# A change to a kernel

A Trainium2 kernel in Tile for eight cores. Each change is traced through the code before it is run; then its result is given, and at the end why.

## The inputs

From the reference program:

~~~python
kernel_name = 'mk_perceiver_d1_seqx_r2_c2c347'
~~~

The reference program's inputs, by name, type and shape, before any split over the cores:

~~~text
x: bfloat16 [8, 128, 512]
ctx_768: bfloat16 [8, 2048, 384]
L0_xattn_Wq: bfloat16 [512, 512]
L0_xattn_Wk: bfloat16 [384, 512]
L0_xattn_Wv: bfloat16 [384, 512]
L0_xattn_Wo: bfloat16 [512, 512]
L0_xattn_bo: bfloat16 [512]
L0_attn_Wq: bfloat16 [512, 512]
L0_attn_bq: bfloat16 [512]
L0_attn_Wk: bfloat16 [512, 512]
L0_attn_bk: bfloat16 [512]
L0_attn_Wv: bfloat16 [512, 512]
L0_attn_bv: bfloat16 [512]
L0_ffn_w1: bfloat16 [2048, 512]
L0_ffn_b1: bfloat16 [2048]
L0_ffn_w2: bfloat16 [512, 2048]
L0_ffn_b2: bfloat16 [512]
~~~

## The kernel

This version passes the check below.

~~~python
from concourse import mybir
import concourse.bass as bass
from concourse.replica_groups import get_cc_xor_peer_info
BF = mybir.dt.bfloat16
F32 = mybir.dt.float32
F16 = mybir.dt.float16
U16 = mybir.dt.uint16
ALU = mybir.AluOpType
ACTF = mybir.ActivationFunctionType
PSUM = bass.MemoryType.PSUM
ET = mybir.EngineType
EPS = 1e-5
def input_shard_spec():
    a = ("core_a", "core_b", "hbm")
    return {"x": (a, None, None), "ctx_768": (a, None, None)}
def kernel(tc, ins, outs):
    nc = tc.nc
    out = outs[0]
    with tc.tile_pool(name="sb", bufs=1) as sb, tc.tile_pool(name="wk", bufs=2) as wkp, \
            tc.tile_pool(name="ps", bufs=1, space=PSUM) as ps:
        with tc.manual_schedule(engines={ET.PE, ET.Activation, ET.DVE, ET.Pool, ET.SP}):
            mine = body(nc, tc, ins, sb, wkp, ps)
        ends = [sb.tile([128, 7, 256], BF, name=f"ends{a}") for a in range(2)]
        for a in range(2):
            nc.gpsimd.memset(ends[a][:], 0.0)
        with tc.collective(replica_groups=[list(range(8))], shared_outs=[e[:] for e in ends], sems=2) as cc:
            cc.wait_entry_barrier(synchronizes=[e[:] for e in ends])
            for arm in tc.SwitchCoreId([ET.Pool], n=128):
                rank = arm.logical % 8
                if rank == 0:
                    inc = 0
                    for r in range(1, 8):
                        p = get_cc_xor_peer_info(arm.logical + r, r, node_id_4=arm.node_id_4)
                        inc += bin(p.peer_dma_mask).count("1")
                    for a in range(2):
                        cc.wait_inc(cc.sems[a], inc, acquire=[ends[a][:]])
                else:
                    p = get_cc_xor_peer_info(arm.logical, rank, node_id_4=arm.node_id_4)
                    for a in range(2):
                        cc.remote_dma(ends[a][:, rank - 1, :], mine[a][:], remote_sem=cc.sems[a], pid=p.peer_pid,
                                      routing_id=p.peer_routing_id, dma_engine_mask=p.peer_dma_mask)
        for a in range(2):
            nc.scalar.dma_start(out=out[0, :, a * 256:(a + 1) * 256], in_=mine[a][:])
        for a in range(2):
            nc.sync.dma_start(out=out[1:8, :, a * 256:(a + 1) * 256].rearrange("r p f -> p r f"), in_=ends[a][:])
def body(nc, tc, ins, sb, wkp, ps):
    mm = nc.tensor.matmul
    BANK = 2048
    def bank(b, shape, dtype=F32, name="pb"):
        return ps.tile(shape, dtype, name=f"{name}{b}", offset=b * BANK)
    jw = sb.tile([128, 512], BF, name="jw")
    nc.vector.memset(jw[:], 0.0)
    epst = sb.tile([128, 1], F32, name="epst")
    nc.vector.memset(epst[:], EPS)
    dum = sb.tile([128, 1], F32, name="dum")
    nc.scalar.activation(dum[:], epst[:], ACTF.Sqrt)
    sel0 = sb.tile([128, 128], BF, name="sel0")
    nc.vector.memset(sel0[:], 0.0)
    nc.vector.memset(sel0[0:1, :], 1.0)
    sel0k = sb.tile([128, 128], BF, name="sel0k")
    nc.vector.memset(sel0k[:], 0.0)
    nc.vector.memset(sel0k[0:1, :], 65536.0)
    row = {}
    for nm in ("bo", "bv"):
        row[nm] = sb.tile([128, 512], BF, name=nm)
        nc.gpsimd.memset(row[nm][:], 0.0)
    bq16 = sb.tile([128, 512], F16, name="bq16")
    brow = sb.tile([128, 128], BF, name="brow")
    nc.vector.memset(brow[:], 0.0)
    ident = sb.tile([128, 128], BF, name="ident")
    nc.gpsimd.memset(ident[:], 0.0)
    nc.gpsimd.affine_select(out=ident[:], in_=ident[:], pattern=[[-1, 128]], compare_op=ALU.not_equal,
                            fill=1.0, base=0, channel_multiplier=1)
    x = sb.tile([128, 512], BF, name="x")
    ctx0 = [sb.tile([128, 3, 256], BF, name=f"ctx0{c}") for c in range(2)]
    ctxT = [None] + [sb.tile([128, 3, 512], BF, name=f"ctxT{c}") for c in range(1, 4)]
    wk = [sb.tile([128, 3, 256], BF, name=f"wkk{c}") for c in range(2)]
    wv = sb.tile([128, 3, 512], BF, name="wvv")
    wq = sb.tile([128, 4, 512], BF, name="wq")
    cin = ins["ctx_768"][0]
    wkin = ins["L0_xattn_Wk"].rearrange("(k p) n -> p k n", p=128)
    for c in range(2):
        nc.sync.dma_start(out=wk[c][:], in_=wkin[:, :, c * 256:(c + 1) * 256])
        if c == 1:
            nc.sync.dma_start(out=x[:], in_=ins["x"][0])
        nc.sync.dma_start_transpose(out=ctx0[c][:], in_=cin[c * 256:(c + 1) * 256, :])
    nc.sync.dma_start(out=wv[:], in_=ins["L0_xattn_Wv"].rearrange("(k p) n -> p k n", p=128))
    nc.sync.dma_start(out=wq[:], in_=ins["L0_xattn_Wq"].rearrange("(k p) n -> p k n", p=128))
    for c in range(1, 4):
        nc.sync.dma_start_transpose(out=ctxT[c][:], in_=cin[c * 512:(c + 1) * 512, :])
    w2T = [sb.tile([128, 4, 512], BF, name=f"w2T{i}") for i in range(4)]
    for i in range(4):
        nc.sync.dma_start_transpose(out=w2T[i][:], in_=ins["L0_ffn_w2"][:, i * 512:(i + 1) * 512])
    def wload(name, key):
        t = sb.tile([128, 4, 512], BF, name=name)
        nc.sync.dma_start(out=t[:], in_=ins[key].rearrange("(k p) n -> p k n", p=128))
        return t
    b2r = sb.tile([1, 512], BF, name="b2r")
    for t, key in ((row["bo"], "L0_xattn_bo"), (row["bv"], "L0_attn_bv"), (b2r, "L0_ffn_b2")):
        nc.sync.dma_start(out=t[0:1, :], in_=ins[key][:].unsqueeze(0))
    for key, r0, n in (("L0_ffn_b1", 0, 16), ("L0_attn_bq", 16, 4), ("L0_attn_bk", 20, 4)):
        nc.sync.dma_start(out=brow[r0:r0 + n, :], in_=ins[key][:].rearrange("(r f) -> r f", f=128))
    wo = wload("wo", "L0_xattn_Wo")
    aq = wload("aq", "L0_attn_Wq")
    ak = wload("ak", "L0_attn_Wk")
    av = wload("av", "L0_attn_Wv")
    w1T = sb.tile([128, 4, 2048], BF, name="w1T")
    for i in range(4):
        nc.sync.dma_start_transpose(out=w1T[:, :, i * 512:(i + 1) * 512], in_=ins["L0_ffn_w1"][i * 512:(i + 1) * 512, :])
    V = sb.tile([128, 16, 8, 65], BF, name="V")
    nc.gpsimd.memset(V[:, :, :, 64:65], 1.0)
    nc.gpsimd.memset(bq16[:], 0.0)
    maskT = sb.tile([128, 128], BF, name="maskT")
    nc.gpsimd.memset(maskT[:], 0.0)
    nc.gpsimd.affine_select(out=maskT[:], in_=maskT[:], pattern=[[1, 128]], compare_op=ALU.is_ge,
                            fill=-1e30, base=0, channel_multiplier=-1)
    ind = sb.tile([128, 24, 128], BF, name="ind")
    nc.gpsimd.memset(ind[:], 0.0)
    nc.gpsimd.affine_select(out=ind[:], in_=ind[:], pattern=[[-1, 24], [0, 128]], compare_op=ALU.not_equal,
                            fill=1.0, base=0, channel_multiplier=1)
    def warm(n, b, cols=128):
        if n:
            j = bank(b, [128, cols], name="junk")
            for _ in range(n):
                mm(j[:], lhsT=jw[:, 0:128], rhs=jw[:, 0:cols], start=True, stop=True)
    def ln_scale(st):
        mv = wkp.tile([128, 2], F32, name="mv")
        sd = wkp.tile([128, 1], F32, name="sd")
        rs = wkp.tile([128, 1], F32, name="rs")
        nmr = wkp.tile([128, 1], F32, name="nmr")
        nc.vector.bn_aggr(mv[:], st[:])
        nc.scalar.activation(sd[:], mv[:, 1:2], ACTF.Sqrt, bias=epst[:])
        nc.vector.reciprocal(rs[:], sd[:])
        nc.vector.tensor_scalar(nmr[:], mv[:, 0:1], rs[:], -1.0, ALU.mult, ALU.mult)
        return mv, rs, nmr
    def ln_apply(src, sc, dst):
        mv, rs, nmr = sc
        nc.vector.tensor_scalar(dst[0][:], src[0], mv[:, 0:1], rs[:], ALU.subtract, ALU.mult)
        nc.scalar.activation(dst[1][:], src[1], ACTF.Identity, bias=nmr[:], scale=rs[:])
    def transpose2(src, dst, b, copy):
        pt = bank(b, [128, 2, 128], BF, name="pt")
        for k in range(2):
            nc.tensor.transpose(pt[:, k, :], src[:, k * 128:(k + 1) * 128], ident[:])
        copy(dst[:], pt[:])
    def halves(name, shape):
        return [sb.tile(shape, BF, name=f"{name}{h}") for h in range(2)]
    xn = halves("xn", [128, 256])
    xnT = halves("xnT", [128, 2, 128])
    qT = sb.tile([128, 4, 128], BF, name="qT")
    kT = [sb.tile([128, 4, 512], BF, name=f"kT{c}") for c in range(4)]
    warm(6, 0, 512)
    turn = [0]
    def kvbank():
        turn[0] += 1
        return 4 + turn[0] % 2
    def kproj(n):
        c, m = 1 + n // 4, n % 4
        kp = bank(kvbank(), [128, 512], name="pb")
        for k in range(3):
            mm(kp[:], lhsT=wk[m // 2][:, k, (m % 2) * 128:(m % 2 + 1) * 128], rhs=ctxT[c][:, k, :], start=(k == 0), stop=(k == 2))
        nc.vector.tensor_copy(kT[c][:, m, :], kp[:])
    def kproj_first(h, m):
        kp = bank(((2, 3, 4, 5), (0, 1, 6, 7))[h][m], [128, 256], name="kf")
        for k in range(3):
            mm(kp[:], lhsT=wk[m // 2][:, k, (m % 2) * 128:(m % 2 + 1) * 128], rhs=ctx0[h][:, k, :], start=(k == 0), stop=(k == 2))
        (nc.scalar.copy if m % 2 else nc.vector.tensor_copy)(kT[0][:, m, h * 256:(h + 1) * 256], kp[:])
    def simexp(t):
        c, tt = t // 4, t % 4
        sp = ps.tile([128, 2, 4, 128], F32, name=f"sp{t % 2}", offset=(t % 2) * 2 * BANK)
        for m in range(4):
            for par in range(2):
                r = par * 64
                mm(sp[:, par, m, :], lhsT=kT[c][r:r + 64, m, tt * 128:(tt + 1) * 128], rhs=qT[r:r + 64, m, :],
                   start=True, stop=True)
        P = sb.tile([128, 2, 4, 128], BF, name=f"P{t % 4}")
        nc.scalar.activation(P[:], sp[:], ACTF.Exp, scale=0.125)
        return P
    def vproj(t):
        c, tt = t // 4, t % 4
        vp = bank(kvbank(), [128, 512], name="pb")[:].rearrange("p (h d) -> p h d", d=64)
        for k in range(3):
            l = ctxT[c][:, k, tt * 128:(tt + 1) * 128] if c else ctx0[tt // 2][:, k, (tt % 2) * 128:(tt % 2 + 1) * 128]
            mm(vp, lhsT=l, rhs=wv[:, k, :], start=(k == 0), stop=(k == 2))
        if t % 2 and t < 15:
            nc.scalar.copy(V[:, t, :, 0:64], vp)
        else:
            nc.vector.tensor_copy(V[:, t, :, 0:64], vp)
    def attv(t, P):
        for h in range(8):
            mm(O[h // 4][:, h % 4, :], lhsT=P[:, h % 2, h // 2, :], rhs=V[:, t, h, :],
               start=(t == 0 and h % 4 == 0), stop=(t == 15 and h % 4 == 3))
    RC = 1.5 * 2.0 ** 30
    def quant_bits(ap):
        nc.vector.tensor_scalar(ap.bitcast(U16), ap.bitcast(U16), RC, RC, ALU.add, ALU.subtract)
    def quant_ovf(dst, ap):
        nc.vector.tensor_scalar(dst, ap, 65536.0, None, ALU.mult)
    w2q = [t[:].bitcast(F16) for t in w2T]
    def w2_step(i, h, s):
        src = w2T[i][:, 2 * h:2 * h + 2, :]
        dst = w2q[i][:, 2 * h:2 * h + 2, :]
        if s == 0:
            nc.vector.tensor_scalar(dst, src, 2.0 ** -8, None, ALU.mult)
        elif s == 1:
            quant_bits(dst)
        else:
            quant_ovf(dst, dst)
    work = [(i, h, s) for i in range(4) for s in range(3) for h in range(2)]
    for m in range(2):
        kproj_first(0, m)
    st = wkp.tile([128, 6], F32, name="st1")
    mv = wkp.tile([128, 2], F32, name="mv")
    sd = wkp.tile([128, 1], F32, name="sd")
    rs = wkp.tile([128, 1], F32, name="rs")
    nc.vector.bn_stats(st[:], x[:])
    nc.vector.bn_aggr(mv[:], st[:])
    nc.scalar.activation(sd[:], mv[:, 1:2], ACTF.Sqrt, bias=epst[:])
    for m in range(2, 4):
        kproj_first(0, m)
    nc.vector.reciprocal(rs[:], sd[:])
    for h in range(2):
        nc.vector.tensor_scalar(xn[h][:], x[:, h * 256:(h + 1) * 256], mv[:, 0:1], rs[:], ALU.subtract, ALU.mult)
    for m in range(4):
        kproj_first(1, m)
    transpose2(xn[0], xnT[0], 2, nc.scalar.copy)
    transpose2(xn[1], xnT[1], 3, nc.scalar.copy)
    vproj(0)
    vproj(1)
    qp = bank(0, [128, 4, 128], name="qp")
    for m in range(4):
        for k in range(4):
            mm(qp[:, m, :], lhsT=wq[:, k, m * 128:(m + 1) * 128], rhs=xnT[k // 2][:, k % 2, :],
               start=(m == 0 and k == 0), stop=(m == 3 and k == 3))
    nc.vector.tensor_copy(qT[:], qp[:])
    def cols(a):
        return slice(a * 256, (a + 1) * 256)
    def x1_pre(dst, a):
        mm(dst, lhsT=ident[:], rhs=x[:, cols(a)], start=True, stop=False)
        mm(dst, lhsT=sel0[:], rhs=row["bo"][:, cols(a)], start=False, stop=False)
    On = halves("On", [128, 4, 64])
    OT = halves("OT", [128, 2, 128])
    def x1_main(dst, a, stop):
        for k in range(4):
            mm(dst, lhsT=OT[k // 2][:, k % 2, :], rhs=wo[:, k, cols(a)], start=False, stop=(stop and k == 3))
    O = [bank(6 + b, [128, 4, 65], name="O") for b in range(2)]
    kproj(0)
    kproj(1)
    fill = [((), (2, 3)), ((2, 3), (4, 5)), ((4, 5), (6, 7)), ((6, 7), (8, 9)), ((8, 9), (10, 11)),
            ((10, 11, 12), ()), ((13, 14), ()), ((15,), ())]
    Ps = []
    for i in range(8):
        Ps += [simexp(2 * i), simexp(2 * i + 1)]
        vs_, ks_ = fill[i]
        seq = [(f, n) for j in range(3) for f, l in ((vproj, vs_), (kproj, ks_)) for n in l[j:j + 1]]
        for f, n in seq[:2]:
            f(n)
        if i:
            attv(2 * i - 2, Ps.pop(0))
            attv(2 * i - 1, Ps.pop(0))
        for f, n in seq[2:]:
            f(n)
        if i == 7:
            x1 = [bank(b, [128, 256], name="x1") for b in (5, 4)]
            x2 = [bank(b, [128, 256], name="x2") for b in (0, 1)]
            x1_pre(x1[0][:], 0)
            attv(14, Ps.pop(0))
            x1_pre(x1[1][:], 1)
            x1_pre(x2[0][:], 0)
            attv(15, Ps.pop(0))
            x1_pre(x2[1][:], 1)
        for _ in range(5):
            if i >= 2 and i < 7 and work:
                w2_step(*work.pop(0))
    assert not work
    nc.gpsimd.tensor_copy(bq16[0:1, :], b2r[:])
    nc.scalar.activation(dum[:], epst[:], ACTF.Sqrt)
    rz = [wkp.tile([128, 4], F32, name=f"rz{b}") for b in range(2)]
    for b in range(2):
        nc.vector.reciprocal(rz[b][:], O[b][:, :, 64])
    for b in range(2):
        nc.vector.tensor_tensor(On[b][:], O[b][:, :, 0:64], rz[b][:].unsqueeze(2).to_broadcast([128, 4, 64]), ALU.mult)
    warm(4, 3)
    transpose2(On[0][:].rearrange("p a b -> p (a b)"), OT[0], 2, nc.scalar.copy)
    transpose2(On[1][:].rearrange("p a b -> p (a b)"), OT[1], 3, nc.vector.tensor_copy)
    warm(3, 6)
    st = wkp.tile([128, 2, 6], F32, name="st")
    for a in range(2):
        x1_main(x1[a][:], a, True)
        nc.vector.bn_stats(st[:, a, :], x1[a][:])
    for a in range(2):
        x1_main(x2[a][:], a, False)
    y = halves("y", [128, 256])
    yT = halves("yT", [128, 2, 128])
    def bias_pre(t, j0, n):
        mm(t[:].rearrange("p a b -> p (a b)"), lhsT=brow[:], rhs=ind[:, j0:j0 + n, :].rearrange("p a b -> p (a b)"),
           start=True, stop=False)
    qp = bank(6, [128, 4, 128], name="qq")
    kp = [bank(7, [128, 2, 128], name="kk"), None]
    bias_pre(qp, 16, 4)
    bias_pre(kp[0], 20, 2)
    sc = ln_scale(st)
    ln_apply([x1[0][:], x1[1][:]], sc, y)
    warm(4, 3)
    transpose2(y[0], yT[0], 2, nc.vector.tensor_copy)
    transpose2(y[1], yT[1], 3, nc.scalar.copy)
    nc.scalar.activation(dum[:], epst[:], ACTF.Exp)
    kp[1] = bank(5, [128, 2, 128], name="kk")
    bias_pre(kp[1], 22, 2)
    def proj(dst, w, m0, n):
        for kh in range(2):
            for m in range(n):
                for k in (2 * kh, 2 * kh + 1):
                    mm(dst[:, m, :], lhsT=w[:, k, (m0 + m) * 128:(m0 + m + 1) * 128], rhs=yT[kh][:, k % 2, :],
                       start=False, stop=(m == n - 1 and k == 3))
    qT2 = sb.tile([128, 4, 128], BF, name="qT2")
    kT2 = halves("kT2", [128, 2, 128])
    proj(qp, aq, 0, 4)
    nc.vector.tensor_copy(qT2[:], qp[:])
    for h in range(2):
        proj(kp[h], ak, 2 * h, 2)
        nc.scalar.copy(kT2[h][:], kp[h][:])
    lg = bank(4, [128, 128], name="lg")
    mm(lg[:], lhsT=ident[:], rhs=maskT[:], start=True, stop=False)
    vv = [bank(b, [128, 256], name="vv") for b in (2, 3)]
    def vmm(a, k):
        mm(vv[a][:], lhsT=yT[k // 2][:, k % 2, :], rhs=av[:, k, cols(a)], start=(k == 0), stop=False)
    def vbias(a):
        mm(vv[a][:], lhsT=sel0[:], rhs=row["bv"][:, cols(a)], start=False, stop=True)
    for k in range(3):
        vmm(0, k)
    for k in range(4):
        mm(lg[:], lhsT=kT2[k // 2][:, k % 2, :], rhs=qT2[:, k, :], start=False, stop=(k == 3))
    vmm(0, 3)
    vbias(0)
    for k in range(4):
        vmm(1, k)
    vbias(1)
    nm = wkp.tile([128, 1], F32, name="nm")
    nc.vector.tensor_reduce(nm[:], lg[:], axis=mybir.AxisListType.X, op=ALU.max, negate=True)
    vs = halves("vs", [128, 256])
    nc.vector.tensor_copy(vs[0][:], vv[0][:])
    pe = wkp.tile([128, 128], F32, name="pe")
    zs = wkp.tile([128, 1], F32, name="zs")
    nc.scalar.activation(pe[:], lg[:], ACTF.Exp, bias=nm[:], accum_out=zs[:])
    nc.scalar.copy(vs[1][:], vv[1][:])
    nc.scalar.activation(dum[:], epst[:], ACTF.Sqrt)
    rz2 = wkp.tile([128, 1], F32, name="rz2")
    nc.vector.reciprocal(rz2[:], zs[:])
    pT = wkp.tile([128, 128], BF, name="pT")
    nc.vector.tensor_scalar(pT[:], pe[:], rz2[:], float(512.0 ** -0.5), ALU.mult, ALU.mult)
    for a in range(2):
        mm(x2[a][:], lhsT=ident[:], rhs=y[a][:], start=False, stop=False)
    def hp_pre(g):
        t = bank((6, 7, 5, 4)[g], [128, 4, 128], name="hp")
        bias_pre(t, 4 * g, 4)
        return t
    hp = [hp_pre(0), hp_pre(1), hp_pre(2)]
    st = wkp.tile([128, 2, 6], F32, name="st")
    for a in range(2):
        mm(x2[a][:], lhsT=pT[:], rhs=vs[a][:], start=False, stop=True)
        nc.vector.bn_stats(st[:, a, :], x2[a][:])
    z = halves("z", [128, 256])
    zT = halves("zT", [128, 2, 128])
    hp.append(hp_pre(3))
    sc = ln_scale(st)
    ln_apply([x2[0][:], x2[1][:]], sc, z)
    warm(9, 3, 256)
    transpose2(z[0], zT[0], 2, nc.vector.tensor_copy)
    transpose2(z[1], zT[1], 3, nc.scalar.copy)
    hq = []
    for g in range(4):
        for kh in range(2):
            for m in range(4):
                j = 4 * g + m
                for k in (2 * kh, 2 * kh + 1):
                    mm(hp[g][:, m, :], lhsT=w1T[:, k, j * 128:(j + 1) * 128], rhs=zT[kh][:, k % 2, :],
                       start=False, stop=(m == 3 and k == 3))
        r = sb.tile([128, 4, 128], F16, name=f"hr{g}")
        nc.scalar.activation(r[:], hp[g][:], ACTF.Relu, scale=2.0 ** -8)
        quant_bits(r[:])
        quant_ovf(r[:], r[:])
        hq.append(r)
    mine = halves("mine", [128, 256])
    fo = [bank(b, [128, 256], name="fo") for b in (2, 3)]
    for a in range(2):
        mm(fo[a][:], lhsT=sel0k[:], rhs=bq16[:, cols(a)], start=True, stop=False)
    for a in range(2):
        for j in range(16):
            mm(fo[a][:], lhsT=hq[j // 4][:, j % 4, :], rhs=w2q[j // 4][:, j % 4, cols(a)], start=False, stop=(j == 15))
        f16 = sb.tile([128, 256], F16, name=f"f16{a}")
        nc.scalar.activation(f16[:], fo[a][:], ACTF.Copy, scale=2.0 ** -16)
        nc.vector.tensor_tensor(mine[a][:], f16[:], x2[a][:], ALU.add)
    return mine
~~~

## The check

Each version is built for the chip and then run in the instruction-level simulator with its race detector on. The run must end, and the outputs must be finite and agree with the reference within bounds. A version can fail by a data race, a semaphore race, a deadlock, NaN or inf, wrong values, a read of memory that it has not written, or a refusal by the build. The simulator fills memory that was never written with NaN and refuses most reads of bytes that still belong to an earlier tile. Tile gives a tile its slot at its first write; tiles of one tag take their slots in the order in which the code first writes them, while other ready work may be reordered; a deadlock over slots is found when the kernel is built.

## Change 1, to the kernel above

~~~diff
--- before.py
+++ after.py
@@ -10,6 +10,7 @@
 PSUM = bass.MemoryType.PSUM
 ET = mybir.EngineType
 EPS = 1e-5
+GUARDED = (ET.PE, ET.Activation, ET.DVE)
 def input_shard_spec():
     a = ("core_a", "core_b", "hbm")
     return {"x": (a, None, None), "ctx_768": (a, None, None)}
@@ -57,6 +58,8 @@
     sel0 = sb.tile([128, 128], BF, name="sel0")
     nc.vector.memset(sel0[:], 0.0)
     nc.vector.memset(sel0[0:1, :], 1.0)
+    onec = sb.tile([128, 1], BF, name="onec")
+    nc.gpsimd.memset(onec[:], 1.0)
     sel0k = sb.tile([128, 128], BF, name="sel0k")
     nc.vector.memset(sel0k[:], 0.0)
     nc.vector.memset(sel0k[0:1, :], 65536.0)
@@ -137,11 +140,13 @@
         mv, rs, nmr = sc
         nc.vector.tensor_scalar(dst[0][:], src[0], mv[:, 0:1], rs[:], ALU.subtract, ALU.mult)
         nc.scalar.activation(dst[1][:], src[1], ACTF.Identity, bias=nmr[:], scale=rs[:])
-    def transpose2(src, dst, b, copy):
-        pt = bank(b, [128, 2, 128], BF, name="pt")
+    def lo_main(b):
+        return lambda shape, dtype: bank(b, shape, dtype, name="lo")[:]
+    def transpose2(src, dst, place, copy):
+        pt = place([128, 2, 128], BF)
         for k in range(2):
             nc.tensor.transpose(pt[:, k, :], src[:, k * 128:(k + 1) * 128], ident[:])
-        copy(dst[:], pt[:])
+        copy(dst[:], pt)
     def halves(name, shape):
         return [sb.tile(shape, BF, name=f"{name}{h}") for h in range(2)]
     xn = halves("xn", [128, 256])
@@ -185,7 +190,7 @@
             nc.scalar.copy(V[:, t, :, 0:64], vp)
         else:
             nc.vector.tensor_copy(V[:, t, :, 0:64], vp)
-    def attv(t, P):
+    def attv(t, P, O):
         for h in range(8):
             mm(O[h // 4][:, h % 4, :], lhsT=P[:, h % 2, h // 2, :], rhs=V[:, t, h, :],
                start=(t == 0 and h % 4 == 0), stop=(t == 15 and h % 4 == 3))
@@ -221,8 +226,8 @@
         nc.vector.tensor_scalar(xn[h][:], x[:, h * 256:(h + 1) * 256], mv[:, 0:1], rs[:], ALU.subtract, ALU.mult)
     for m in range(4):
         kproj_first(1, m)
-    transpose2(xn[0], xnT[0], 2, nc.scalar.copy)
-    transpose2(xn[1], xnT[1], 3, nc.scalar.copy)
+    transpose2(xn[0], xnT[0], lo_main(2), nc.scalar.copy)
+    transpose2(xn[1], xnT[1], lo_main(3), nc.scalar.copy)
     vproj(0)
     vproj(1)
     qp = bank(0, [128, 4, 128], name="qp")
@@ -254,139 +259,229 @@
         for f, n in seq[:2]:
             f(n)
         if i:
-            attv(2 * i - 2, Ps.pop(0))
-            attv(2 * i - 1, Ps.pop(0))
+            attv(2 * i - 2, Ps.pop(0), O)
+            attv(2 * i - 1, Ps.pop(0), O)
         for f, n in seq[2:]:
             f(n)
         if i == 7:
             x1 = [bank(b, [128, 256], name="x1") for b in (5, 4)]
             x2 = [bank(b, [128, 256], name="x2") for b in (0, 1)]
             x1_pre(x1[0][:], 0)
-            attv(14, Ps.pop(0))
+            attv(14, Ps.pop(0), O)
             x1_pre(x1[1][:], 1)
             x1_pre(x2[0][:], 0)
-            attv(15, Ps.pop(0))
+            attv(15, Ps.pop(0), O)
             x1_pre(x2[1][:], 1)
-        for _ in range(5):
-            if i >= 2 and i < 7 and work:
+        for _ in range(4):
+            if i >= 1 and i < 7 and work:
                 w2_step(*work.pop(0))
     assert not work
     nc.gpsimd.tensor_copy(bq16[0:1, :], b2r[:])
     nc.scalar.activation(dum[:], epst[:], ACTF.Sqrt)
-    rz = [wkp.tile([128, 4], F32, name=f"rz{b}") for b in range(2)]
-    for b in range(2):
-        nc.vector.reciprocal(rz[b][:], O[b][:, :, 64])
-    for b in range(2):
-        nc.vector.tensor_tensor(On[b][:], O[b][:, :, 0:64], rz[b][:].unsqueeze(2).to_broadcast([128, 4, 64]), ALU.mult)
-    warm(4, 3)
-    transpose2(On[0][:].rearrange("p a b -> p (a b)"), OT[0], 2, nc.scalar.copy)
-    transpose2(On[1][:].rearrange("p a b -> p (a b)"), OT[1], 3, nc.vector.tensor_copy)
-    warm(3, 6)
-    st = wkp.tile([128, 2, 6], F32, name="st")
-    for a in range(2):
-        x1_main(x1[a][:], a, True)
-        nc.vector.bn_stats(st[:, a, :], x1[a][:])
-    for a in range(2):
-        x1_main(x2[a][:], a, False)
-    y = halves("y", [128, 256])
-    yT = halves("yT", [128, 2, 128])
     def bias_pre(t, j0, n):
         mm(t[:].rearrange("p a b -> p (a b)"), lhsT=brow[:], rhs=ind[:, j0:j0 + n, :].rearrange("p a b -> p (a b)"),
            start=True, stop=False)
-    qp = bank(6, [128, 4, 128], name="qq")
-    kp = [bank(7, [128, 2, 128], name="kk"), None]
-    bias_pre(qp, 16, 4)
-    bias_pre(kp[0], 20, 2)
-    sc = ln_scale(st)
-    ln_apply([x1[0][:], x1[1][:]], sc, y)
-    warm(4, 3)
-    transpose2(y[0], yT[0], 2, nc.vector.tensor_copy)
-    transpose2(y[1], yT[1], 3, nc.scalar.copy)
-    nc.scalar.activation(dum[:], epst[:], ACTF.Exp)
-    kp[1] = bank(5, [128, 2, 128], name="kk")
-    bias_pre(kp[1], 22, 2)
-    def proj(dst, w, m0, n):
-        for kh in range(2):
-            for m in range(n):
-                for k in (2 * kh, 2 * kh + 1):
-                    mm(dst[:, m, :], lhsT=w[:, k, (m0 + m) * 128:(m0 + m + 1) * 128], rhs=yT[kh][:, k % 2, :],
-                       start=False, stop=(m == n - 1 and k == 3))
-    qT2 = sb.tile([128, 4, 128], BF, name="qT2")
-    kT2 = halves("kT2", [128, 2, 128])
-    proj(qp, aq, 0, 4)
-    nc.vector.tensor_copy(qT2[:], qp[:])
-    for h in range(2):
-        proj(kp[h], ak, 2 * h, 2)
-        nc.scalar.copy(kT2[h][:], kp[h][:])
-    lg = bank(4, [128, 128], name="lg")
-    mm(lg[:], lhsT=ident[:], rhs=maskT[:], start=True, stop=False)
-    vv = [bank(b, [128, 256], name="vv") for b in (2, 3)]
-    def vmm(a, k):
-        mm(vv[a][:], lhsT=yT[k // 2][:, k % 2, :], rhs=av[:, k, cols(a)], start=(k == 0), stop=False)
-    def vbias(a):
-        mm(vv[a][:], lhsT=sel0[:], rhs=row["bv"][:, cols(a)], start=False, stop=True)
-    for k in range(3):
-        vmm(0, k)
-    for k in range(4):
-        mm(lg[:], lhsT=kT2[k // 2][:, k % 2, :], rhs=qT2[:, k, :], start=False, stop=(k == 3))
-    vmm(0, 3)
-    vbias(0)
-    for k in range(4):
-        vmm(1, k)
-    vbias(1)
-    nm = wkp.tile([128, 1], F32, name="nm")
-    nc.vector.tensor_reduce(nm[:], lg[:], axis=mybir.AxisListType.X, op=ALU.max, negate=True)
-    vs = halves("vs", [128, 256])
-    nc.vector.tensor_copy(vs[0][:], vv[0][:])
-    pe = wkp.tile([128, 128], F32, name="pe")
-    zs = wkp.tile([128, 1], F32, name="zs")
-    nc.scalar.activation(pe[:], lg[:], ACTF.Exp, bias=nm[:], accum_out=zs[:])
-    nc.scalar.copy(vs[1][:], vv[1][:])
-    nc.scalar.activation(dum[:], epst[:], ACTF.Sqrt)
-    rz2 = wkp.tile([128, 1], F32, name="rz2")
-    nc.vector.reciprocal(rz2[:], zs[:])
-    pT = wkp.tile([128, 128], BF, name="pT")
-    nc.vector.tensor_scalar(pT[:], pe[:], rz2[:], float(512.0 ** -0.5), ALU.mult, ALU.mult)
-    for a in range(2):
-        mm(x2[a][:], lhsT=ident[:], rhs=y[a][:], start=False, stop=False)
+    def attention_out(O, x1, x2, lo, wrm):
+        rz = wkp.tile([128, 2, 4], F32, name="rz")
+        for b in range(2):
+            nc.vector.reciprocal(rz[:, b, :], O[b][:, :, 64])
+        for b in range(2):
+            nc.vector.tensor_tensor(On[b][:], O[b][:, :, 0:64], rz[:, b, :].unsqueeze(2).to_broadcast([128, 4, 64]),
+                                    ALU.mult)
+        wrm(4, 3)
+        transpose2(On[0][:].rearrange("p a b -> p (a b)"), OT[0], lo(2), nc.scalar.copy)
+        transpose2(On[1][:].rearrange("p a b -> p (a b)"), OT[1], lo(3), nc.vector.tensor_copy)
+        wrm(3, 6)
+        st = wkp.tile([128, 2, 6], F32, name="st")
+        for a in range(2):
+            x1_main(x1[a][:], a, True)
+            nc.vector.bn_stats(st[:, a, :], x1[a][:])
+        for a in range(2):
+            x1_main(x2[a][:], a, False)
+        return st, rz
+    def self_attention(x1, st, x2, lo, wrm, flag=(lambda: None,) * 2):
+        y = halves("y", [128, 256])
+        yT = halves("yT", [128, 2, 128])
+        qp = bank(6, [128, 4, 128], name="qq")
+        kp = [bank(7, [128, 2, 128], name="kk"), None]
+        bias_pre(qp, 16, 4)
+        bias_pre(kp[0], 20, 2)
+        sc = ln_scale(st)
+        ln_apply([x1[0][:], x1[1][:]], sc, y)
+        wrm(4, 3)
+        transpose2(y[0], yT[0], lo(2), nc.vector.tensor_copy)
+        transpose2(y[1], yT[1], lo(3), nc.scalar.copy)
+        flag[0]()
+        nc.scalar.activation(dum[:], epst[:], ACTF.Exp)
+        kp[1] = bank(5, [128, 2, 128], name="kk")
+        bias_pre(kp[1], 22, 2)
+        def proj(dst, w, m0, n):
+            for kh in range(2):
+                for m in range(n):
+                    for k in (2 * kh, 2 * kh + 1):
+                        mm(dst[:, m, :], lhsT=w[:, k, (m0 + m) * 128:(m0 + m + 1) * 128], rhs=yT[kh][:, k % 2, :],
+                           start=False, stop=(m == n - 1 and k == 3))
+        qT2 = sb.tile([128, 4, 128], BF, name="qT2")
+        kT2 = halves("kT2", [128, 2, 128])
+        proj(qp, aq, 0, 4)
+        nc.vector.tensor_copy(qT2[:], qp[:])
+        for h in range(2):
+            proj(kp[h], ak, 2 * h, 2)
+            nc.scalar.copy(kT2[h][:], kp[h][:])
+        lg = bank(4, [128, 128], name="lg")
+        mm(lg[:], lhsT=ident[:], rhs=maskT[:], start=True, stop=False)
+        vv = [lo(b)([128, 256], F32) for b in (2, 3)]
+        def vmm(a, k):
+            mm(vv[a], lhsT=yT[k // 2][:, k % 2, :], rhs=av[:, k, cols(a)], start=(k == 0), stop=False)
+        def vbias(a):
+            mm(vv[a], lhsT=sel0[:], rhs=row["bv"][:, cols(a)], start=False, stop=True)
+        for k in range(3):
+            vmm(0, k)
+        for k in range(4):
+            mm(lg[:], lhsT=kT2[k // 2][:, k % 2, :], rhs=qT2[:, k, :], start=False, stop=(k == 3))
+        vmm(0, 3)
+        vbias(0)
+        for k in range(4):
+            vmm(1, k)
+        vbias(1)
+        nm = wkp.tile([128, 1], F32, name="nm")
+        nc.vector.tensor_reduce(nm[:], lg[:], axis=mybir.AxisListType.X, op=ALU.max, negate=True)
+        vs = halves("vs", [128, 256])
+        nc.vector.tensor_copy(vs[0][:], vv[0])
+        pe = wkp.tile([128, 128], F32, name="pe")
+        zs = wkp.tile([128, 1], F32, name="zs")
+        nc.scalar.activation(pe[:], lg[:], ACTF.Exp, bias=nm[:], accum_out=zs[:])
+        nc.scalar.copy(vs[1][:], vv[1])
+        nc.scalar.activation(dum[:], epst[:], ACTF.Sqrt)
+        rz2 = wkp.tile([128, 1], F32, name="rz2")
+        nc.vector.reciprocal(rz2[:], zs[:])
+        pT = wkp.tile([128, 128], BF, name="pT")
+        nc.vector.tensor_scalar(pT[:], pe[:], rz2[:], float(512.0 ** -0.5), ALU.mult, ALU.mult)
+        for a in range(2):
+            mm(x2[a][:], lhsT=ident[:], rhs=y[a][:], start=False, stop=False)
+        flag[1]()
+        hp = [hp_pre(0), hp_pre(1), hp_pre(2)]
+        st = wkp.tile([128, 2, 6], F32, name="st")
+        for a in range(2):
+            mm(x2[a][:], lhsT=pT[:], rhs=vs[a][:], start=False, stop=True)
+            nc.vector.bn_stats(st[:, a, :], x2[a][:])
+        return hp, st
     def hp_pre(g):
         t = bank((6, 7, 5, 4)[g], [128, 4, 128], name="hp")
         bias_pre(t, 4 * g, 4)
         return t
-    hp = [hp_pre(0), hp_pre(1), hp_pre(2)]
-    st = wkp.tile([128, 2, 6], F32, name="st")
+    def ffn_in(hp, st, x2, lo, wrm):
+        z = halves("z", [128, 256])
+        zT = halves("zT", [128, 2, 128])
+        hp.append(hp_pre(3))
+        sc = ln_scale(st)
+        ln_apply([x2[0][:], x2[1][:]], sc, z)
+        wrm(9, 3, 256)
+        transpose2(z[0], zT[0], lo(2), nc.vector.tensor_copy)
+        transpose2(z[1], zT[1], lo(3), nc.scalar.copy)
+        hq = []
+        for g in range(4):
+            for kh in range(2):
+                for m in range(4):
+                    j = 4 * g + m
+                    for k in (2 * kh, 2 * kh + 1):
+                        mm(hp[g][:, m, :], lhsT=w1T[:, k, j * 128:(j + 1) * 128], rhs=zT[kh][:, k % 2, :],
+                           start=False, stop=(m == 3 and k == 3))
+            r = sb.tile([128, 4, 128], F16, name=f"hr{g}")
+            nc.scalar.activation(r[:], hp[g][:], ACTF.Relu, scale=2.0 ** -8)
+            quant_bits(r[:])
+            quant_ovf(r[:], r[:])
+            hq.append(r)
+        return hq
+    def ffn_out(hq, fo):
+        for a in range(2):
+            mm(fo[a][:, 0:256], lhsT=sel0k[:], rhs=bq16[:, cols(a)], start=True, stop=False)
+        for a in range(2):
+            for j in range(16):
+                mm(fo[a][:, 0:256], lhsT=hq[j // 4][:, j % 4, :], rhs=w2q[j // 4][:, j % 4, cols(a)],
+                   start=False, stop=(j == 15))
+    st, rz = attention_out(O, x1, x2, lo_main, warm)
+    LIM = 1e15
+    bad = wkp.tile([128, 8], BF, name="bad")
+    clamp = wkp.tile([128, 8], F32, name="clamp")
+    rz8 = rz[:].rearrange("p a b -> p (a b)")
+    def find_bad():
+        nc.vector.tensor_scalar(clamp[:], rz8, 1.0 / LIM, LIM, ALU.max, ALU.min)
+        nc.vector.tensor_tensor(bad[:], clamp[:], rz8, ALU.not_equal)
+    nbad = wkp.tile([1, 1], mybir.dt.int32, name="nbad")
+    def count_bad():
+        fl = bank(7, [128, 8], name="fl")
+        mm(fl[0:1, :], lhsT=onec[:], rhs=bad[:], start=True, stop=True)
+        nc.vector.tensor_reduce(nbad[:], fl[0:1, :], axis=mybir.AxisListType.X, op=ALU.add)
+    hp, st = self_attention(x1, st, x2, lo_main, warm, (find_bad, count_bad))
+    hq = ffn_in(hp, st, x2, lo_main, warm)
+    fo = [bank(b, [128, 512], name="fo") for b in (2, 3)]
+    ffn_out(hq, fo)
+    redo = nc.values_load(nbad[0:1, 0:1], engines=GUARDED, min_val=0, max_val=1024)
+    with tc.If(redo > 0):
+        exact_path(nc, locals())
+    mine = halves("mine", [128, 256])
     for a in range(2):
-        mm(x2[a][:], lhsT=pT[:], rhs=vs[a][:], start=False, stop=True)
-        nc.vector.bn_stats(st[:, a, :], x2[a][:])
-    z = halves("z", [128, 256])
-    zT = halves("zT", [128, 2, 128])
-    hp.append(hp_pre(3))
-    sc = ln_scale(st)
-    ln_apply([x2[0][:], x2[1][:]], sc, z)
-    warm(9, 3, 256)
-    transpose2(z[0], zT[0], 2, nc.vector.tensor_copy)
-    transpose2(z[1], zT[1], 3, nc.scalar.copy)
-    hq = []
-    for g in range(4):
-        for kh in range(2):
-            for m in range(4):
-                j = 4 * g + m
-                for k in (2 * kh, 2 * kh + 1):
-                    mm(hp[g][:, m, :], lhsT=w1T[:, k, j * 128:(j + 1) * 128], rhs=zT[kh][:, k % 2, :],
-                       start=False, stop=(m == 3 and k == 3))
-        r = sb.tile([128, 4, 128], F16, name=f"hr{g}")
-        nc.scalar.activation(r[:], hp[g][:], ACTF.Relu, scale=2.0 ** -8)
-        quant_bits(r[:])
-        quant_ovf(r[:], r[:])
-        hq.append(r)
-    mine = halves("mine", [128, 256])
-    fo = [bank(b, [128, 256], name="fo") for b in (2, 3)]
-    for a in range(2):
-        mm(fo[a][:], lhsT=sel0k[:], rhs=bq16[:, cols(a)], start=True, stop=False)
-    for a in range(2):
-        for j in range(16):
-            mm(fo[a][:], lhsT=hq[j // 4][:, j % 4, :], rhs=w2q[j // 4][:, j % 4, cols(a)], start=False, stop=(j == 15))
         f16 = sb.tile([128, 256], F16, name=f"f16{a}")
-        nc.scalar.activation(f16[:], fo[a][:], ACTF.Copy, scale=2.0 ** -16)
+        nc.scalar.activation(f16[:], fo[a][:, 0:256], ACTF.Copy, scale=2.0 ** -16)
         nc.vector.tensor_tensor(mine[a][:], f16[:], x2[a][:], ALU.add)
     return mine
+def exact_path(nc, e):
+    mm, bank, sb, wkp = e["mm"], e["bank"], e["sb"], e["wkp"]
+    qT, kT, V, ind, ident, fo, x2 = e["qT"], e["kT"], e["V"], e["ind"], e["ident"], e["fo"], e["x2"]
+    nc.scalar.activation(e["dum"][:], e["epst"][:], ACTF.Exp)
+    def lo(b):
+        def view(shape, dtype):
+            n = 1
+            for d in shape[1:]:
+                n *= d
+            if dtype == F32:
+                v = fo[b - 2][:, 0:n]
+            else:
+                v = fo[b - 2][:, 0:n // 2].bitcast(dtype)
+            return v if len(shape) == 2 else v.rearrange("p (a b) -> p a b", b=shape[2])
+        return view
+    def wrm(*_):
+        pass
+    mx = sb.tile([128, 8, 4], F32, name="mx")
+    for h in range(8):
+        m, r = h // 2, (h % 2) * 64
+        for c in range(4):
+            s = bank(4 + c, [128, 512], name="ms")
+            mm(s[:], lhsT=qT[r:r + 64, m, :], rhs=kT[c][r:r + 64, m, :], start=True, stop=True)
+            nc.vector.tensor_reduce(mx[:, h, c:c + 1], s[:], axis=mybir.AxisListType.X, op=ALU.max)
+    nm8 = sb.tile([128, 8], F32, name="nm8")
+    nc.vector.tensor_reduce(nm8[:], mx[:], axis=mybir.AxisListType.X, op=ALU.max, negate=True)
+    parts = sb.tile([128, 128], BF, name="parts")
+    nc.vector.memset(parts[:], 0.0)
+    nc.vector.tensor_copy(parts[:, 0:8], nm8[:])
+    nc.vector.tensor_tensor(parts[:, 8:16], nm8[:], parts[:, 0:8], ALU.subtract)
+    nmT = sb.tile([128, 128], BF, name="nmT")
+    pt = lo(2)([128, 128], BF)
+    nc.tensor.transpose(pt, parts[:], ident[:])
+    nc.vector.tensor_copy(nmT[:], pt)
+    O = [bank(6 + b, [128, 4, 65], name="O") for b in range(2)]
+    for t in range(16):
+        c, tt = t // 4, t % 4
+        P = sb.tile([128, 2, 4, 128], BF, name=f"P{t % 2}")
+        for par in range(2):
+            sp = bank(4 + par, [128, 4, 128], name="sx")
+            r = par * 64
+            for m in range(4):
+                mm(sp[:, m, :], lhsT=kT[c][r:r + 64, m, tt * 128:(tt + 1) * 128], rhs=qT[r:r + 64, m, :],
+                   start=(m == 0), stop=False)
+            for m in range(4):
+                h = 2 * m + par
+                mm(sp[:, m, :], lhsT=ind[:, h, :], rhs=nmT[:], start=False, stop=False)
+                mm(sp[:, m, :], lhsT=ind[:, 8 + h, :], rhs=nmT[:], start=False, stop=(m == 3))
+            nc.scalar.activation(P[:, par], sp[:], ACTF.Exp, scale=0.125)
+        e["attv"](t, P, O)
+    nc.scalar.activation(e["dum"][:], e["epst"][:], ACTF.Sqrt)
+    x1 = [bank(b, [128, 256], name="x1") for b in (5, 4)]
+    for a in range(2):
+        e["x1_pre"](x1[a][:], a)
+        e["x1_pre"](x2[a][:], a)
+    st, _ = e["attention_out"](O, x1, x2, lo, wrm)
+    hp, st = e["self_attention"](x1, st, x2, lo, wrm)
+    hq = e["ffn_in"](hp, st, x2, lo, wrm)
+    e["ffn_out"](hq, fo)
~~~

### Trace

1. Hunks in order.
 - `GUARDED`: PE, Activation, DVE.
 - `onec`: [128,1] BF, Pool memset.
 - `transpose2` takes `place`. `lo_main(b)` makes a PSUM tile `lo2` or `lo3`, replacing `pt`, and later `vv`.
 - `attv` takes `O`.
 - The w2 filler goes from 5 steps over i=2..6 to 4 steps over i=1..6.
 - The straight-line tail becomes `attention_out`, `self_attention`, `ffn_in`, `ffn_out`. `rz` is now one [128,2,4] F32 tile.
 - New `bad`, `clamp`, `fl` (bank 7) and `nbad` (int32). `fo` grows to [128,512].
 - `values_load`, `tc.If(redo > 0)` and `exact_path` are new; the final add stays after the If.

2. Filler count. `work` holds 4·3·2 = 24 items. The new loop offers 4 trips for each of i=1,2,3,4,5,6, so 24, and `assert not work` holds. Order within a tensor stays (i,s,h), so step 0 on a half precedes steps 1 and 2 on it. Could starting at i=1 block DVE forever? The w2T transposes are on SP after the ctxT loads, each destination is a fresh tile, and SP waits on no DVE result before them. It is only a possible stall.

3. `lo2`/`lo3` tiles. `lo2` tiles in order, in bank 2: xn transpose (BF, 512 bytes), On transpose, y transpose, vv (F32, 1024 bytes), z transpose; then `fo2`. Each has its copy to SBUF before the next first write in PE order. PSUM slots are padded to a bank, and `junk3` already mixes 128 and 256 columns. For `lo3`, `wrm(4, 3)` and `wrm(9, 3, 256)` put junk in bank 3 between tiles. In the last case vv[1] is read by `nc.scalar.copy(vs[1][:], vv[1])`, issued before the junk. That release needs no later PE work, so no cycle arises. `place(...)` already returns an AP, so `copy(dst[:], pt)` and `mm(vv[a], ...)` need no `[:]`.

4. Name resolution. `hp_pre` is defined after `self_attention` but before its call. `(lambda: None,) * 2` is a tuple of two lambdas. `exact_path(nc, locals())` looks up mm, bank, sb, wkp, qT, kT, V, ind, ident, fo, x2, dum, epst, attv, x1_pre, attention_out, self_attention, ffn_in and ffn_out; all are locals of `body` by then, cell variables included. The inner `qp`, `kp` and `st` are function locals. `st, rz = attention_out(...)` receives both returned values.

5. `find_bad`. `rz8` flattens 2×4 to 8 columns of F32 written by the two reciprocals. `clamp` is max with 1e-15 then min with 1e15, both exact selections in fp32, so an in-range value compares equal and `bad` is 0. The row sums are of exp(s/8); for the inputs on which the unguarded kernel is accurate, a sum outside 1e±15 is unlikely. The call sits after both y transposes; DVE order and tile dependencies put it after the reciprocals. No other `rz` tile appears before the If.

6. `count_bad`. `fl` is in bank 7. Earlier owner: `kk7`, read by `nc.scalar.copy(kT2[0]...)`. Next owner: `hp7` from `hp_pre(1)`. Trip: PE issues the x2 += y matmuls, then the `fl` matmul (K=128, M=1, N=8, start and stop), then hp_pre(0); hp_pre(1) waits for the reduce. Does DVE need PE's later work before that reduce? DVE order is pT, reduce, bn_stats(x2[0]); the reduce needs only `fl`. No cycle. `onec` is written by Pool over all 128 partitions, `bad` by DVE over [128,8]. Rows beyond partition 0 of `fl` are not read. The reduce reads F32 PSUM and writes one int32 to SBUF, legal for VectorE placement.

7. Is an int32 output of an add reduction refused as low-precision accumulation? The value is a count from 0 to 8·128 = 1024, and the Trainium skill says the Vector engine computes in FP32, with integers exact below 2^24, so the value is exact. How the builder's check treats int32 is not printed; the risk remains open.

8. `values_load(nbad[0:1, 0:1], engines=GUARDED, min_val=0, max_val=1024)`. The bound matches 1024. The load reads an SBUF tile DVE has written, and Tile tracks it as a read. Which engines work inside the If? exact_path calls nc.scalar, nc.vector, nc.tensor; `parts` is cleared by `nc.vector.memset`; no gpsimd or sync call appears in it or in the four helpers. So every body engine holds the register. How the If is lowered under `manual_schedule`, which lists Pool and SP too, is not printed.

9. Slots for the body, which is built though probably not taken. PSUM: `fo` holds banks 2 and 3, `x2` banks 0 and 1. The body places ms in 4..7, O in 6,7, sx in 4,5, x1 in 5,4, then qq6, kk7, kk5, lg4 and hp 6,7,5,4. Does any need bank 2 or 3? `lo` there views `fo` itself, and `wrm` does nothing, so junk3 and junk6 are absent. Middle trip t=7: kT[1], tt=3, P1, sx in 4 and 5; P1 was last read by attv(5). Last trip t=15: kT[3], tt=3, stop on h%4==3. After it x1 takes banks 5 and 4 once Exp has read sx.

10. SBUF slots in the body. y, yT, z, zT, vs, qT2, kT2 and hr repeat tags with bufs=1. Main y's last reader is the x2 += y matmul, and hr's is `ffn_out`; both precede the body. wkp tags have two slots: `rz` main plus one; `st`, `mv` and the others rotate after their readers. No old tile is read after its replacement: after the If `body` touches only `fo`, `x2`, `f16` and `mine`. No slot deadlock closes here.

11. Body operands. `lo` in BF: n=128 gives fo[:,0:64] bitcast to 128; n=256 gives 128 columns bitcast then split b=128. The transposes thus write BF views with BF inputs, 256 or 512 contiguous bytes. ms output is 512 F32, one bank. `parts` columns 0..15 hold high and low parts of −max; after transposing, ind row h and row 8+h select them, both below 24. In sx, start only at m=0 clears the bank, and later slices find clear bits and overwrite. x2 is restarted by `x1_pre` with start=True. Growth is mx, nm8, parts, nmT, onec and small wkp tiles, about 1 KiB.

12. After the If, ACT reads `fo[a][:, 0:256]` and DVE reads x2. On the untaken path the main ffn_out filled exactly those columns with start first, and the copy reads no other column. No unwritten bytes are reached.

13. Weighing. No fault is shown by the printed lines. The riskiest new access is the register read of `nbad` and the branch on it; it closes on the reduce over `fl[0:1, :]` and on the body staying within `GUARDED`. The residual risks are a builder objection to the int32 add reduction and the If inside the manual schedule. The forecast is a pass.

Verdict before the run: it passes the check (chance of passing: 70 in 100).

### Result

The version was refused by the build.

~~~text
ValueError: Not accumulating in float32! This might be a precision bug. Fix or silence `with nc.allow_low_precision(reason=...):`
~~~

## Trying a fix

Step 7 names the fault. The refused instruction is the `ALU.add` reduction in `count_bad`, whose destination `nbad` is int32, so the sum is not kept in float32. A repair can sum into an F32 tile and convert the finished count for `values_load` with a separate copy.

~~~diff
--- before.py
+++ after.py
@@ -413,5 +413,7 @@
         fl = bank(7, [128, 8], name="fl")
         mm(fl[0:1, :], lhsT=onec[:], rhs=bad[:], start=True, stop=True)
-        nc.vector.tensor_reduce(nbad[:], fl[0:1, :], axis=mybir.AxisListType.X, op=ALU.add)
+        nsum = wkp.tile([1, 1], F32, name="nsum")
+        nc.vector.tensor_reduce(nsum[:], fl[0:1, :], axis=mybir.AxisListType.X, op=ALU.add)
+        nc.vector.tensor_copy(nbad[:], nsum[:])
     hp, st = self_attention(x1, st, x2, lo_main, warm, (find_bad, count_bad))
     hq = ffn_in(hp, st, x2, lo_main, warm)
~~~

The only add reduction now ends in F32, and the other reductions are maxima into F32. A count from 0 to 1024 converts exactly to int32. `nsum` adds two 4-byte slots before padding, and bank 7 is still released by the reduction. The refusal came before `values_load`, the If and `exact_path` were built, so a hidden fault there is the main risk. A pass remains more likely. Chance of passing: 68 in 100.

The patched version passed the check.

The run confirms that the sum in F32 with a separate copy into `nbad` satisfies the build, and that the rest of the change builds and passes the check; the patched version was not run on a chip. The patch cures the fault for the check: the reduction itself now writes float32. It keeps the guard whole, adding one [1, 1] tile and one Vector copy. The pass does not show that the body of `tc.If(redo > 0)` was executed.

## Why change 1 failed

The rule comes from the build's message: an add reduction with `tensor_reduce` must have a float32 result unless the build is told to allow low precision. The rule looks at the dtype of the output, so a small exact count does not exempt it. Before the change no such case arose: the kernel's one `tensor_reduce` was an `ALU.max` into an F32 tile, and the sum through `accum_out=zs[:]` also went to F32.

On a chip. The build refuses this version, so no program exists and nothing reaches a chip.

The trace in hindsight. Step 7 asked the right question: "Is an int32 output of an add reduction refused as low-precision accumulation?" It then argued from the exactness of the count and left the build's check as an open risk. Exact arithmetic does not answer a check on the dtype of the result. Step 6 called the int32 write legal by placement, without asking about the accumulation dtype, and step 13 ranked the objection as residual and wrongly forecast a pass.

The trace's other open risk, the If inside the manual schedule, did not come true: the patched version builds with it. The bound of 1024 in step 8 fits, because `bad` holds 8 flags on each of 128 partitions.

To carry over. When a change adds an add reduction, check the dtype of its output tile against the build's float32 accumulation check; that the values are exact integers does not satisfy it. If an integer is needed afterwards, sum into F32 and convert the finished value with a separate copy. The message also offers `nc.allow_low_precision(reason=...)`, which silences the check and was not tried here.
